# Embedding-sum chunks scheduled per output tile within a block instead of per block, on the vector and scalar engines

A Trainium2 kernel in raw Bass, reviewed for correctness before it was run.

## The reference

~~~python
import numpy as np
import jax
import jax.numpy as jnp
def _softmax(x, axis=-1):
    return jax.nn.softmax(x, axis=axis)
def _gelu(x):
    return jax.nn.gelu(x, approximate=True)
def _silu(x):
    return jax.nn.silu(x)
def _sigmoid(x):
    return jax.nn.sigmoid(x)
def _layernorm(x, axis=-1, eps=1e-05):
    m = jnp.mean(x, axis=axis, keepdims=True)
    v = jnp.var(x, axis=axis, keepdims=True)
    return (x - m) / jnp.sqrt(v + eps)
def _scatter_add(tgt, idx, src, axis=0):
    return tgt.at[idx].add(src)
def _segment_sum(src, seg, n):
    return jax.ops.segment_sum(src, seg, n)
kernel_name = 'mk_rec_standalone_d1_rec_r8_a6f00c'
def setup_inputs(seed: int=0):
    np.random.seed(seed)
    _w = jnp.asarray
    def _rec_inputs():
        import jax
        import jax.numpy as jnp
        _rk = jax.random.key(seed)
        r_sequence_ids = jax.random.randint(jax.random.fold_in(_rk, 1), (1024, 200), 35, 109962, jnp.int32)
        return r_sequence_ids
    r_sequence_ids = _rec_inputs()
    def _L0_rec_setup():
        import jax, jax.numpy as jnp
        import numpy as np
        N_ITEMS = 12500
        HIDDEN = 512
        BATCH = 64
        SEQ = 200
        key = jax.random.key(seed)
        k1, k2, k3 = jax.random.split(key, 3)
        sequence_ids = jax.random.randint(k1, (BATCH, SEQ), 0, 13750, dtype=jnp.int64 if jax.config.jax_enable_x64 else jnp.int32)
        emb_table = jax.random.normal(k2, (N_ITEMS, HIDDEN), dtype=jnp.float32) * 0.02
        proj_w = jax.random.normal(k3, (HIDDEN, N_ITEMS), dtype=jnp.float32) * 0.02
        proj_b = jnp.zeros((N_ITEMS,), dtype=jnp.float32)
        return {'sequence_ids': sequence_ids, 'emb_table': emb_table, 'proj_w': proj_w, 'proj_b': proj_b}
    _L0_rec_all = _L0_rec_setup()
    _L0_rec_in = {k: v for k, v in _L0_rec_all.items() if k in ('emb_table', 'proj_w', 'proj_b')}
    del _L0_rec_all
    return {'r_sequence_ids': r_sequence_ids, 'L0_rec_emb_table': _L0_rec_in['emb_table'], 'L0_rec_proj_w': _L0_rec_in['proj_w'], 'L0_rec_proj_b': _L0_rec_in['proj_b']}
def reference(r_sequence_ids, L0_rec_emb_table, L0_rec_proj_w, L0_rec_proj_b):
    import jax
    import jax.numpy as jnp
    def _L0_rec_ref(sequence_ids, emb_table, proj_w, proj_b):
        import jax, jax.numpy as jnp
        import numpy as np
        N_ITEMS = 12500
        HIDDEN = 512
        BATCH = 64
        SEQ = 200
        valid = sequence_ids < emb_table.shape[0]
        safe_ids = jnp.where(valid, sequence_ids, 0)
        seq_emb = emb_table[safe_ids]
        seq_emb = seq_emb * valid[..., None].astype(seq_emb.dtype)
        denom = jnp.maximum(valid.sum(axis=1, keepdims=True).astype(seq_emb.dtype), 1.0)
        user_repr = seq_emb.sum(axis=1) / denom
        logits = user_repr @ proj_w + proj_b
        return logits
    y = _L0_rec_ref(r_sequence_ids, L0_rec_emb_table, L0_rec_proj_w, L0_rec_proj_b)
    return y
_drawn_inputs = setup_inputs
def setup_inputs(seed=0):
    import zlib
    import numpy as np
    out = dict(_drawn_inputs(seed))
    spreads = {'L0_rec_proj_b': (0.0, 0.1)}
    factors = {'L0_rec_emb_table': 2.918, 'L0_rec_proj_w': 2.914}
    for name, (base, spread) in spreads.items():
        noise = np.random.default_rng([zlib.crc32(name.encode()), seed]).standard_normal(out[name].shape)
        drawn = base * np.exp(spread * noise) if base else spread * noise
        out[name] = jnp.asarray(drawn.astype(out[name].dtype))
    for name, factor in factors.items():
        out[name] = (out[name] * factor).astype(out[name].dtype)
    return out
~~~

## The kernel before

This version passed the check below.

~~~python
import concourse.bass as bass
from concourse import mybir
from contextlib import ExitStack
def mean_embedding_projection(nc, ids, table, proj, bias, out, FAST=36,
                              JOIN=(0, 6, 11, 16, 21, 26, 31, 36)):
    F32, F32R, BF16 = mybir.dt.float32, mybir.dt.float32r, mybir.dt.bfloat16
    I32, U32 = mybir.dt.int32, mybir.dt.uint32
    ALU, ACT, AX = mybir.AluOpType, mybir.ActivationFunctionType, mybir.AxisListType
    P = 128
    USERS, SEQ = ids.shape
    ITEMS, HID = table.shape
    TILES = USERS // P
    K = HID // P
    TOP = 8
    BW = 500
    NB = ITEMS // BW
    CH = 4
    BACK = 2
    TURNS = TOP // BACK
    LISTED = -(-FAST // TOP) * TOP
    PARTS = FAST // CH
    CHUNKS = PARTS * TILES
    BLOCKS = JOIN[-1] + NB
    RAW, SPLIT, BIAS, STAGE, ROWS, LISTS = 2, 4, 3, 2, 4, 2
    POOL_TILES = 4
    BANKS = 6
    LEAD_W = 5
    LEAD_BIAS = 2
    PART_AT = (0, 32, 64)
    BIAS_ROWS = PART_AT[-1] + NB
    LEAD_LOW = SPLIT - 1
    HIGH_AFTER, LOW_AFTER, BIAS_AFTER = (5, 7), (4, 6), (2, 3)
    MORE = -(-(SEQ - FAST) // TOP)
    AGAIN = LISTED - FAST
    KEY_OPS = 4
    SORT_OPS = KEY_OPS + 2 * (LISTED // TOP)
    assert NB <= PART_AT[1] and BIAS_ROWS <= P
    assert CH == 4 and PARTS >= 3 and NB * BW == ITEMS and PARTS * CH == FAST and TOP % CH == 0 and PARTS * POOL_TILES % ROWS == 0
    assert len(JOIN) == TILES and JOIN[0] == 0 and TILES % POOL_TILES == 0 and POOL_TILES % LISTS == 0
    def tiles(q):
        here = [t for t in range(TILES) if JOIN[t] <= q < JOIN[t] + NB]
        return here[0], len(here)
    def after_block(q):
        return sum(tiles(x)[1] for x in range(q + 1))
    most_tiles = max(tiles(q)[1] for q in range(BLOCKS))
    def due(q):
        def step(c):
            t, j = divmod(c, PARTS)
            return max(0, JOIN[t - 1] - 2 - (j + 1) * (JOIN[t - 1] - JOIN[t]) // PARTS)
        return [c for c in range(PARTS, CHUNKS) if step(c) == q]
    assert sorted(sum(map(due, range(BLOCKS)), [])) == list(range(PARTS, CHUNKS))
    def gathered(c):
        return CH * (c // ROWS + 1)
    w_view = proj.rearrange("(k p) n -> p k n", p=P)
    out_view = out.rearrange("(m p) n -> p m n", p=P)
    ids_view = ids.rearrange("(m p) s -> p m s", p=P)
    bias_view = bias.rearrange("(b n) -> b n", n=BW)
    ctx = ExitStack()
    with ctx:
        def sb(name, shape, dt):
            return ctx.enter_context(nc.sbuf_tensor(name, shape, dt))
        def sem(name):
            return ctx.enter_context(nc.semaphore(name))
        ids_sb = sb("ids_sb", [P, TILES, SEQ], I32)
        shift = sb("shift", [P, SEQ], F32)
        key = sb("key", [P, SEQ], F32)
        top = sb("top", [P, LISTED], F32)
        index = sb("index", [P, LISTS, LISTED], U32)
        count = sb("count", [P, TILES], F32)
        count1 = sb("count1", [P, TILES], F32)
        inv_count = sb("inv_count", [P, TILES], F32)
        limit = sb("limit", [P, MORE], I32)
        over = sb("over", [P, TILES, MORE], F32)
        ones = sb("ones", [P, 1], F32)
        zero = sb("zero", [P, 1], F32)
        hit = sb("hit", [1, TILES, MORE], F32)
        rounds_f = sb("rounds_f", [1, 2 * TILES], F32)
        need = sb("need", [1, 2 * TILES], I32)
        rows = sb("rows", [P, ROWS, CH, HID], F32)
        sums = sb("sums", [P, CH, HID], F32)
        total = sb("total", [P, HID], F32)
        mean = sb("mean", [P, HID], F32)
        ident = sb("ident", [P, P], F32)
        mean_hi = sb("mean_hi", [P, TILES, K * P], F32R)
        mean_lo = sb("mean_lo", [P, TILES, K * P], F32R)
        fb_key = sb("fb_key", [P, SEQ + AGAIN], F32)
        fb_top = sb("fb_top", [P, TOP], F32)
        fb_index = sb("fb_index", [P, TOP], U32)
        fb_rows = sb("fb_rows", [P, BACK + 1, HID], F32)
        w_raw = sb("w_raw", [P, RAW, K, BW], F32)
        w_hi = sb("w_hi", [P, SPLIT, K, BW], F32R)
        w_lo = sb("w_lo", [P, SPLIT, K, BW], F32R)
        bias_raw = sb("bias_raw", [BIAS_ROWS, BW], F32)
        bias_parts = sb("bias_parts", [BIAS_ROWS, BW], BF16)
        pick = sb("pick", [BIAS_ROWS, NB], BF16)
        bias_sb = sb("bias_sb", [P, BIAS, BW], F32)
        stage = sb("stage", [P, STAGE, most_tiles, BW], F32)
        valid = stage[:, 0].rearrange("p m n -> p (m n)")[:, 0:TILES * SEQ].rearrange("p (t s) -> p t s", t=TILES)
        acc = ctx.enter_context(nc.psum_tensor("acc", [P, BANKS, 512], F32))
        turned = ctx.enter_context(nc.psum_tensor("turned", [P, K * P], F32))
        overs = turned[0:1]
        spread = ctx.enter_context(nc.psum_tensor("spread", [P, 512], F32))
        s_ids0 = sem("first_ids_loaded")
        s_ids = sem("ids_loaded")
        s_const = sem("constants_set")
        s_ident = sem("identity_built")
        s_sort = sem("sort_steps")
        s_index = sem("index_ready")
        s_count = sem("count_steps")
        s_overs = sem("overs_summed")
        s_need = sem("needs_ready")
        s_zeroed = sem("chunks_zeroed")
        s_rows = [sem(f"rows_gathered{i}") for i in range(ROWS)]
        s_summed = sem("chunks_summed")
        s_folded = sem("sums_folded")
        s_mean = sem("means_ready")
        s_turned = sem("means_turned")
        s_mean_hi = sem("mean_hi_ready")
        s_mean_lo = sem("mean_lo_ready")
        s_fb = [sem(f"branch_steps{t}") for t in range(TILES)]
        s_fb_go = sem("branch_index_ready")
        s_fb_rows = sem("branch_rows_gathered")
        s_pool_passed = sem("pool_passed")
        s_dve_passed = sem("dve_passed")
        s_raw = [sem(f"w_loaded{i}") for i in range(RAW)]
        s_bias_zero = sem("bias_rows_zeroed")
        s_bias_raw = sem("bias_loaded")
        s_bias_hi = sem("bias_high_ready")
        s_bias_parts = sem("bias_split_steps")
        s_pick = sem("pick_steps")
        s_spread = sem("bias_spread")
        s_bias = sem("bias_ready")
        s_w_hi = sem("w_hi_ready")
        s_w_lo = sem("w_lo_ready")
        s_product = sem("products_done")
        s_moved = sem("banks_freed")
        s_stored = [sem(f"stored{i}") for i in range(STAGE)]
        block = ctx.enter_context(nc.Block())
        def further(engine, t):
            return (engine.value_load(need[0:1, bass.ds(t + TILES, 1)], min_val=0, max_val=MORE),
                    engine.value_load(need[0:1, bass.ds(t, 1)], min_val=0, max_val=MORE * TILES))
        @block.sync
        def _(sp):
            def load_w(q):
                if q >= RAW:
                    sp.wait_ge(s_w_lo, q - RAW + 1)
                sp.dma_start(w_raw[:, q % RAW], w_view[:, :, bass.ts(q % NB, BW)]).then_inc(s_raw[q % RAW], 16)
            sp.dma_start(ids_sb[:, 0], ids_view[:, 0]).then_inc(s_ids0, 16)
            sp.dma_start(ids_sb[:, 1:], ids_view[:, 1:]).then_inc(s_ids, 16)
            sp.wait_ge(s_bias_zero, 1)
            for at in PART_AT:
                sp.dma_start(bias_raw[at:at + NB], bias_view).then_inc(s_bias_raw, 16)
            for q in range(LEAD_W):
                load_w(q)
            for q in range(BLOCKS):
                if q + LEAD_W < BLOCKS:
                    load_w(q + LEAD_W)
                first, n = tiles(q)
                sp.wait_ge(s_moved, BANKS + after_block(q))
                sp.dma_start(out_view[:, first:first + n, bass.ts(q % NB, BW)],
                             stage[:, q % STAGE, 0:n]).then_inc(s_stored[q % STAGE], 16)
            for i in range(STAGE):
                sp.wait_ge(s_stored[i], 16 * len(range(i, BLOCKS, STAGE)))
        @block.gpsimd
        def _(pool):
            def alone():
                pool.sem_inc(s_pool_passed, 1)
            pool.memset(ident[:], 0.0).then_inc(s_ident, 1)
            pool.wait_ge(s_ident, 1)
            pool.affine_select(out=ident[:], in_=ident[:], compare_op=ALU.not_equal, fill=1.0, base=0,
                               pattern=[[-1, P]], channel_multiplier=1).then_inc(s_ident, 1)
            pool.iota(limit[:], pattern=[[TOP, MORE]], base=FAST, channel_multiplier=0).then_inc(s_ident, 1)
            def gather(dst, column):
                return pool.indirect_dma_start(
                    out=dst, out_offset=None, in_=table,
                    in_offset=bass.IndirectOffsetOnAxis(ap=column, axis=0),
                    bounds_check=ITEMS - 1, oob_is_err=False)
            with pool.Fori(0, TILES // POOL_TILES) as i:
                for tt in range(POOL_TILES):
                    t = POOL_TILES * i + tt
                    for j in range(PARTS):
                        buf = (PARTS * tt + j) % ROWS
                        if CH * j % TOP == 0:
                            pool.wait_ge(s_index, LISTED // TOP * t + (CH * j // TOP + 1))
                        pool.wait_ge(s_zeroed, PARTS * t + (j + 1))
                        alone()
                        for c in range(CH):
                            gather(rows[:, buf, c, :], index[:, tt % LISTS, CH * j + c:CH * j + c + 1]).then_inc(
                                s_rows[buf], 16)
                    pool.wait_ge(s_need, 1)
                    rounds, rounds_before = further(pool, t)
                    with pool.If(rounds > 0):
                        with pool.Fori(0, rounds) as r:
                            for turn in range(TURNS):
                                pool.wait_ge(s_fb_go, TURNS * (rounds_before + r) + (turn + 1))
                                alone()
                                for c in range(BACK):
                                    gather(fb_rows[:, c, :], fb_index[:, BACK * turn + c:BACK * turn + c + 1]).then_inc(
                                        s_fb_rows, 16)
        @block.scalar
        def _(act):
            def clear(c):
                if c >= ROWS:
                    act.wait_ge(s_summed, c - ROWS + 1)
                nc.scalar.activation(rows[:, c % ROWS].rearrange("p c d -> p (c d)"),
                                     zero[:, 0:1].to_broadcast([P, CH * HID]), ACT.Copy).then_inc(s_zeroed, 1)
            def w_high(q):
                if q >= SPLIT:
                    act.wait_ge(s_product, after_block(q - SPLIT))
                act.wait_ge(s_raw[q % RAW], 16 * (q // RAW + 1))
                nc.scalar.activation(w_hi[:, q % SPLIT], w_raw[:, q % RAW], ACT.Copy).then_inc(s_w_hi, 1)
            def mean_high(t):
                act.wait_ge(s_turned, t + 1)
                nc.scalar.activation(mean_hi[:, t], turned[:], ACT.Copy).then_inc(s_mean_hi, 1)
            def bias_copy(q):
                act.wait_ge(s_spread, q + 1)
                if q >= BIAS:
                    act.wait_ge(s_moved, BANKS + after_block(q - BIAS))
                nc.scalar.activation(bias_sb[:, q % BIAS], spread[:, 0:BW], ACT.Copy).then_inc(s_bias, 1)
            act.wait_ge(s_const, 1)
            for c in range(ROWS):
                clear(c)
            act.wait_ge(s_bias_raw, 16 * len(PART_AT))
            nc.scalar.activation(bias_parts[:], bias_raw[:], ACT.Copy).then_inc(s_bias_hi, 1)
            for q in range(RAW):
                w_high(q)
            for c in range(PARTS):
                clear(c + ROWS)
                if c in BIAS_AFTER:
                    bias_copy(BIAS_AFTER.index(c))
                if c in HIGH_AFTER:
                    w_high(RAW + HIGH_AFTER.index(c))
            mean_high(0)
            for q in range(BLOCKS):
                if q + LEAD_BIAS < BLOCKS:
                    bias_copy(q + LEAD_BIAS)
                for c in due(q):
                    if c + ROWS < CHUNKS:
                        clear(c + ROWS)
                if q + SPLIT < BLOCKS:
                    w_high(q + SPLIT)
                if q + 2 in JOIN:
                    mean_high(JOIN.index(q + 2))
        @block.vector
        def _(dve):
            def alone():
                dve.sem_inc(s_dve_passed, 1)
            def keys(dst, t, step, at):
                dve.tensor_scalar(shift[:], ids_sb[:, t], 0.0, float(ITEMS), ALU.is_lt, ALU.mult).then_inc(step, 1)
                dve.wait_ge(step, at + 1)
                dve.tensor_tensor(dst, shift[:], ids_sb[:, t], ALU.add).then_inc(step, 1)
                dve.wait_ge(step, at + 2)
                dve.tensor_scalar(dst, dst, 0.0, -1.0, ALU.max, ALU.mult).then_inc(step, 1)
                dve.wait_ge(step, at + 3)
                dve.tensor_scalar(dst, dst, float(ITEMS), 0.0, ALU.add, ALU.max).then_inc(step, 1)
                dve.wait_ge(step, at + 4)
            def sort(t):
                at = SORT_OPS * t
                keys(key[:], t, s_sort, at)
                for r in range(LISTED // TOP):
                    eight = top[:, TOP * r:TOP * (r + 1)]
                    dve.max(eight, key[:]).then_inc(s_sort, 1)
                    dve.wait_ge(s_sort, at + KEY_OPS + 2 * r + 1)
                    dve.tensor_scalar(index[:, t % LISTS, TOP * r:TOP * (r + 1)], eight, -1.0, float(ITEMS),
                                      ALU.mult, ALU.add).then_inc(s_index, 1)
                    dve.match_replace(key[:], eight, key[:], -1.0).then_inc(s_sort, 1)
                    dve.wait_ge(s_sort, at + KEY_OPS + 2 * r + 2)
            def add_chunk(c):
                t, j = divmod(c, PARTS)
                if j == 0:
                    return
                if j == 1:
                    dve.wait_ge(s_rows[(c - 1) % ROWS], 16 * gathered(c - 1))
                else:
                    dve.wait_ge(s_summed, c)
                dve.wait_ge(s_rows[c % ROWS], 16 * gathered(c))
                dve.tensor_tensor(sums[:], rows[:, (c - 1) % ROWS] if j == 1 else sums[:], rows[:, c % ROWS],
                                  ALU.add).then_inc(s_summed, 2 if j == 1 else 1)
                if j == PARTS - 1:
                    half = CH // 2
                    dve.wait_ge(s_summed, c + 1)
                    dve.tensor_tensor(sums[:, 0:half], sums[:, 0:half], sums[:, half:], ALU.add).then_inc(s_folded, 1)
                    dve.wait_ge(s_folded, 2 * t + 1)
                    dve.tensor_tensor(total[:], sums[:, 0], sums[:, 1], ALU.add).then_inc(s_folded, 1)
            def mean_of(t):
                dve.wait_ge(s_folded, 2 * (t + 1))
                rounds, rounds_before = further(dve, t)
                with dve.If(rounds > 0):
                    keys(fb_key[:, 0:SEQ], t, s_fb[t], 0)
                    at = KEY_OPS
                    for r in range(LISTED // TOP):
                        dve.max(fb_top[:], fb_key[:, 0:SEQ]).then_inc(s_fb[t], 1)
                        dve.wait_ge(s_fb[t], at + 2 * r + 1)
                        dve.match_replace(fb_key[:, 0:SEQ], fb_top[:], fb_key[:, 0:SEQ], -1.0).then_inc(s_fb[t], 1)
                        dve.wait_ge(s_fb[t], at + 2 * r + 2)
                    at += 2 * (LISTED // TOP) + 1
                    dve.tensor_copy(fb_key[:, SEQ:], fb_top[:, TOP - AGAIN:]).then_inc(s_fb[t], 1)
                    dve.wait_ge(s_fb[t], at)
                    per_round = 2 * TURNS + 2
                    with dve.Fori(0, rounds) as r:
                        step = per_round * r + at
                        dve.max(fb_top[:], fb_key[:]).then_inc(s_fb[t], 1)
                        dve.wait_ge(s_fb[t], step + 1)
                        alone()
                        dve.match_replace(fb_key[:], fb_top[:], fb_key[:], -1.0).then_inc(s_fb[t], 1)
                        dve.tensor_scalar(fb_index[:], fb_top[:], -1.0, float(ITEMS), ALU.mult, ALU.add)
                        for turn in range(TURNS):
                            dve.memset(fb_rows[:, 0:BACK, :], 0.0).then_inc(s_fb_go, 1)
                            done = TURNS * (rounds_before + r) + (turn + 1)
                            dve.wait_ge(s_fb_rows, 16 * BACK * done)
                            dve.tensor_reduce(fb_rows[:, BACK, :],
                                              fb_rows[:, 0:BACK, :].rearrange("p c d -> p d c"),
                                              AX.X, ALU.add).then_inc(s_fb[t], 1)
                            dve.wait_ge(s_fb[t], step + (2 + 2 * turn + 1))
                            dve.tensor_tensor(total[:], total[:], fb_rows[:, BACK, :], ALU.add).then_inc(s_fb[t], 1)
                            dve.wait_ge(s_fb[t], step + (2 + 2 * turn + 2))
                            alone()
                dve.tensor_scalar(mean[:], total[:], inv_count[:, t:t + 1], None, ALU.mult).then_inc(s_mean, 1)
            def mean_low(t):
                dve.wait_ge(s_mean_hi, t + 1)
                dve.tensor_tensor(mean_lo[:, t], turned[:], mean_hi[:, t].bitcast(F32), ALU.subtract).then_inc(
                    s_mean_lo, 1)
            def w_low(q):
                dve.wait_ge(s_w_hi, q + 1)
                dve.tensor_tensor(w_lo[:, q % SPLIT], w_raw[:, q % RAW], w_hi[:, q % SPLIT].bitcast(F32),
                                  ALU.subtract).then_inc(s_w_lo, 1)
            def move_out(q):
                first, n = tiles(q)
                dve.wait_ge(s_bias, q + 1)
                if q >= STAGE:
                    dve.wait_ge(s_stored[q % STAGE], 16 * (q // STAGE))
                for r in range(after_block(q) - n, after_block(q)):
                    m = r - (after_block(q) - n)
                    dve.wait_ge(s_product, r + 1)
                    dve.tensor_tensor(stage[:, q % STAGE, m], acc[:, r % BANKS, 0:BW],
                                      bias_sb[:, q % BIAS], ALU.add).then_inc(s_moved, 1)
            dve.memset(zero[:], 0.0).then_inc(s_const, 1)
            dve.memset(bias_raw[:], 0.0).then_inc(s_bias_zero, 1)
            dve.memset(ones[:], 1.0).then_inc(s_moved, BANKS)
            dve.wait_ge(s_ids0, 16)
            sort(0)
            dve.wait_ge(s_ids, 16)
            dve.tensor_scalar(valid, ids_sb[:], float(ITEMS), None, ALU.is_lt).then_inc(s_count, 1)
            dve.wait_ge(s_count, 1)
            dve.tensor_reduce(count[:], valid, AX.X, ALU.add).then_inc(s_count, 1)
            dve.wait_ge(s_count, 2)
            dve.wait_ge(s_ident, 3)
            dve.tensor_tensor(over[:], count[:].rearrange("p (t o) -> p t o", o=1).to_broadcast([P, TILES, MORE]),
                              limit[:].rearrange("p (o r) -> p o r", o=1).to_broadcast([P, TILES, MORE]),
                              ALU.is_gt).then_inc(s_count, 1)
            dve.tensor_scalar(count1[:], count[:], 1.0, None, ALU.max).then_inc(s_count, 1)
            dve.wait_ge(s_count, 4)
            dve.reciprocal(inv_count[:], count1[:]).then_inc(s_count, 1)
            dve.wait_ge(s_ident, 2)
            low, lowest = (slice(at, at + NB) for at in PART_AT[1:])
            dve.tensor_tensor(pick[:], ident[0:BIAS_ROWS, 0:NB], ident[0:BIAS_ROWS, low], ALU.add).then_inc(s_pick, 1)
            dve.wait_ge(s_pick, 1)
            dve.tensor_tensor(pick[:], pick[:], ident[0:BIAS_ROWS, lowest], ALU.add).then_inc(s_pick, 1)
            dve.wait_ge(s_bias_hi, 1)
            dve.tensor_tensor(bias_parts[low], bias_raw[low], bias_parts[low], ALU.subtract)
            dve.tensor_tensor(bias_raw[lowest], bias_raw[lowest], bias_parts[lowest], ALU.subtract).then_inc(s_bias_parts, 1)
            dve.wait_ge(s_bias_parts, 1)
            dve.tensor_copy(bias_parts[lowest], bias_raw[lowest]).then_inc(s_bias_parts, 1)
            dve.wait_ge(s_bias_parts, 2)
            dve.tensor_tensor(bias_parts[lowest], bias_raw[lowest], bias_parts[lowest], ALU.subtract).then_inc(
                s_bias_parts, 1)
            for c in range(PARTS):
                add_chunk(c)
                if c == 2:
                    sort(1)
                if c == 3:
                    dve.wait_ge(s_count, 5)
                    dve.wait_ge(s_overs, 1)
                    dve.tensor_scalar(hit[:].rearrange("o t r -> o (t r)"), overs[0:1, 0:TILES * MORE], 1.0, None,
                                      ALU.min).then_inc(s_count, 1)
                    dve.wait_ge(s_count, 6)
                    dve.memset(rounds_f[:, 0:1], 0.0)
                    for t in range(1, TILES):
                        dve.tensor_reduce(rounds_f[:, t:t + 1], hit[:, 0:t].rearrange("o t r -> o (t r)"), AX.X, ALU.add)
                    dve.tensor_reduce(rounds_f[:, TILES:], hit[:], AX.X, ALU.add).then_inc(s_count, 1)
                    dve.wait_ge(s_count, 7)
                    dve.tensor_copy(need[:], rounds_f[:]).then_inc(s_need, 1)
                    dve.wait_ge(s_need, 1)
                if c in LOW_AFTER:
                    w_low(LOW_AFTER.index(c))
            mean_of(0)
            mean_low(0)
            for q in range(len(LOW_AFTER), LEAD_LOW):
                w_low(q)
            for q in range(BLOCKS):
                for c in due(q):
                    add_chunk(c)
                    if c % PARTS == 0 and c // PARTS + 1 < TILES:
                        sort(c // PARTS + 1)
                if q + 2 in JOIN:
                    mean_of(JOIN.index(q + 2))
                if q + LEAD_LOW < BLOCKS:
                    w_low(q + LEAD_LOW)
                move_out(q)
                if q + 2 in JOIN:
                    mean_low(JOIN.index(q + 2))
        @block.tensor
        def _(pe):
            def turn(t):
                pe.wait_ge(s_mean, t + 1)
                if t:
                    pe.wait_ge(s_mean_lo, t)
                for k in range(K):
                    last = nc.tensor.transpose(turned[:, k * P:(k + 1) * P], mean[:, k * P:(k + 1) * P], ident[:])
                last.then_inc(s_turned, 1)
            def spread_bias(q, j):
                if q:
                    pe.wait_ge(s_bias, j + q)
                block = (j + q) % NB
                nc.tensor.matmul(spread[:, 0:BW], pick[:, bass.ds(block, 1)].to_broadcast([BIAS_ROWS, P]), bias_parts[:],
                                 start=True, stop=True).then_inc(s_spread, 1)
            def products(q, j):
                first, n = tiles(q)
                if q + LEAD_BIAS < BLOCKS:
                    spread_bias(q + LEAD_BIAS, j)
                pe.wait_ge(s_w_lo, j + (q + 1))
                buf = (j + q) % SPLIT
                for m in range(n):
                    r = j * n + (after_block(q) - n + m)
                    pe.wait_ge(s_moved, r + 1)
                    bank = acc[:, bass.ds(r % BANKS, 1), 0:BW].rearrange("p o n -> p (o n)")
                    for k in range(K):
                        hi, lo = (x[:, first + m, k * P:(k + 1) * P] for x in (mean_hi, mean_lo))
                        high, low = (x[:, bass.ds(buf, 1), k].rearrange("p o n -> p (o n)") for x in (w_hi, w_lo))
                        nc.tensor.matmul(bank, hi, high, start=k == 0, stop=False)
                        nc.tensor.matmul(bank, hi, low, start=False, stop=False)
                        last = nc.tensor.matmul(bank, lo, high, start=False, stop=k == K - 1)
                    last.then_inc(s_product, 1)
            pe.wait_ge(s_count, 3)
            pe.wait_ge(s_moved, BANKS)
            nc.tensor.matmul(overs[0:1, 0:TILES * MORE], ones[:], over[:].rearrange("p t r -> p (t r)"),
                             start=True, stop=True).then_inc(s_overs, 1)
            pe.wait_ge(s_pick, 2)
            pe.wait_ge(s_bias_parts, 3)
            for q in range(LEAD_BIAS):
                spread_bias(q, 0)
            pe.wait_ge(s_ident, 2)
            turn(0)
            q = 0
            while q < BLOCKS:
                first, n = tiles(q)
                pe.wait_ge(s_mean_lo, first + n)
                if q + 1 in JOIN:
                    turn(JOIN.index(q + 1))
                run = 1
                while q + run < BLOCKS and tiles(q + run) == (first, n) and q + run + 1 not in JOIN \
                        and q + run != BLOCKS - LEAD_BIAS:
                    run += 1
                if run > 1:
                    with pe.Fori(0, run) as j:
                        products(q, j)
                else:
                    products(q, 0)
                q += run
_INS = ["r_sequence_ids", "L0_rec_emb_table", "L0_rec_proj_w", "L0_rec_proj_b"]
def kernel(**inputs):
    import numpy as _np
    import concourse.bacc as _bacc
    from concourse import mybir as _mybir
    from concourse.bass_utils import run_bass_kernel_spmd as _run
    nc = _bacc.Bacc("TRN2", target_bir_lowering=False, num_devices=1)
    arrays, args = {}, []
    for name in _INS:
        a = _np.ascontiguousarray(inputs[name])
        arrays[f"in_{name}_dram"] = a
        args.append(nc.dram_tensor(f"in_{name}_dram", a.shape, _mybir.dt.from_np(a.dtype), kind="ExternalInput").ap())
    shape = (arrays["in_r_sequence_ids_dram"].shape[0], arrays["in_L0_rec_proj_w_dram"].shape[1])
    args.append(nc.dram_tensor("out_0_dram", shape, _mybir.dt.float32, kind="ExternalOutput").ap())
    mean_embedding_projection(nc, *args)
    r = _run(nc, [arrays], core_ids=[0])
    return r.results[0]["out_0_dram"]
~~~

## The change

The vector engine adds gathered embedding rows for the next user tile while it drains finished projection banks. Until now, all chunks due in a block were added in one burst before that block's banks were moved out. The change measures due times in products (one user tile of one block) and adds each chunk just before the move-out of its product. This spreads the additions and sorts evenly, so that banks are freed more steadily and the tensor engine waits less.

~~~diff
--- before.py
+++ after.py
@@ -42,14 +42,17 @@
         return here[0], len(here)
     def after_block(q):
         return sum(tiles(x)[1] for x in range(q + 1))
     most_tiles = max(tiles(q)[1] for q in range(BLOCKS))
-    def due(q):
-        def step(c):
+    def before(q):
+        return after_block(q - 1) if q > 0 else q
+    def due(q, m):
+        def at(c):
             t, j = divmod(c, PARTS)
-            return max(0, JOIN[t - 1] - 2 - (j + 1) * (JOIN[t - 1] - JOIN[t]) // PARTS)
-        return [c for c in range(PARTS, CHUNKS) if step(c) == q]
-    assert sorted(sum(map(due, range(BLOCKS)), [])) == list(range(PARTS, CHUNKS))
+            first, last = before(JOIN[t - 1] - 2), before(JOIN[t] - 2)
+            return max(0, first - (j + 1) * (first - last) // PARTS)
+        return [c for c in range(PARTS, CHUNKS) if at(c) == before(q) + m]
+    assert sorted(c for q in range(BLOCKS) for m in range(tiles(q)[1]) for c in due(q, m)) == list(range(PARTS, CHUNKS))
     def gathered(c):
         return CH * (c // ROWS + 1)
     w_view = proj.rearrange("(k p) n -> p k n", p=P)
     out_view = out.rearrange("(m p) n -> p m n", p=P)
@@ -233,11 +236,12 @@
             mean_high(0)
             for q in range(BLOCKS):
                 if q + LEAD_BIAS < BLOCKS:
                     bias_copy(q + LEAD_BIAS)
-                for c in due(q):
-                    if c + ROWS < CHUNKS:
-                        clear(c + ROWS)
+                for m in range(tiles(q)[1]):
+                    for c in due(q, m):
+                        if c + ROWS < CHUNKS:
+                            clear(c + ROWS)
                 if q + SPLIT < BLOCKS:
                     w_high(q + SPLIT)
                 if q + 2 in JOIN:
                     mean_high(JOIN.index(q + 2))
@@ -281,8 +285,13 @@
                     dve.wait_ge(s_summed, c + 1)
                     dve.tensor_tensor(sums[:, 0:half], sums[:, 0:half], sums[:, half:], ALU.add).then_inc(s_folded, 1)
                     dve.wait_ge(s_folded, 2 * t + 1)
                     dve.tensor_tensor(total[:], sums[:, 0], sums[:, 1], ALU.add).then_inc(s_folded, 1)
+            def add_due(q, m):
+                for c in due(q, m):
+                    add_chunk(c)
+                    if c % PARTS == 0 and c // PARTS + 1 < TILES:
+                        sort(c // PARTS + 1)
             def mean_of(t):
                 dve.wait_ge(s_folded, 2 * (t + 1))
                 rounds, rounds_before = further(dve, t)
                 with dve.If(rounds > 0):
@@ -330,8 +339,10 @@
                 if q >= STAGE:
                     dve.wait_ge(s_stored[q % STAGE], 16 * (q // STAGE))
                 for r in range(after_block(q) - n, after_block(q)):
                     m = r - (after_block(q) - n)
+                    if m:
+                        add_due(q, m)
                     dve.wait_ge(s_product, r + 1)
                     dve.tensor_tensor(stage[:, q % STAGE, m], acc[:, r % BANKS, 0:BW],
                                       bias_sb[:, q % BIAS], ALU.add).then_inc(s_moved, 1)
             dve.memset(zero[:], 0.0).then_inc(s_const, 1)
@@ -387,12 +398,9 @@
             mean_low(0)
             for q in range(len(LOW_AFTER), LEAD_LOW):
                 w_low(q)
             for q in range(BLOCKS):
-                for c in due(q):
-                    add_chunk(c)
-                    if c % PARTS == 0 and c // PARTS + 1 < TILES:
-                        sort(c // PARTS + 1)
+                add_due(q, 0)
                 if q + 2 in JOIN:
                     mean_of(JOIN.index(q + 2))
                 if q + LEAD_LOW < BLOCKS:
                     w_low(q + LEAD_LOW)
~~~

## The check

The check is the build for the chip, then a run in the instruction-level simulator with its race detector on. The run must end, and the outputs must be finite and agree with the reference within bounds. The ways it can end:

A. it passes
B. a data race: two accesses to the same memory (SBUF, PSUM or DRAM) that nothing orders, a PSUM bank conflict among them
C. a semaphore race: a wait that different increments can meet, or an increment or clear that is not ordered with a wait and can change what the wait sees
D. deadlock or hang: instructions wait on each other for ever, whether the build finds the cycle, the simulator stops, or the run times out
E. NaN or inf turns up in an output or on the way
F. wrong values: finite, but they differ from the reference by more than the check allows
G. a read of memory that was never written or still holds another tile's data, or an access out of bounds
H. the build refuses the kernel: no space, an operand or instruction that the hardware rules do not allow, or a check of the builder such as low-precision accumulation
I. the chip stops the program with an error

## The review, before the run

Constants: PARTS = 9, ROWS = 4, SPLIT = 4, BANKS = 6. `tiles(q)` gives n = 1 for q 0–5, 2 for 6–10, 3 for 11–15, 4 for 16–20 and 5 for 21–24. So `before(9)` = 12, `before(14)` = 25, `before(15)` = 28 and `before(19)` = 43.

**Partition of chunks.** `at(c)` is non-negative, and each product index belongs to exactly one (q, m), so the new assert holds. For j = 8, `at` equals `before(JOIN[t]-2)`, which is m = 0. The last chunk therefore still precedes `mean_of(t)`. Safe.

**Buffers.**
- `index`: `sort(t+1)` overwrites the list of tile t-1, whose gathers were awaited through `s_rows` in that tile's chunks. Safe.
- `rows`: `clear` still waits `s_summed`, and gathers still wait `s_zeroed`. Safe.
- `sums` and `total`: vector-engine order and the `s_folded` waits are unchanged. Safe.
- `stage`, `acc`, `bias_sb`: the waits on `s_stored`, `s_product`, `s_moved` and `s_bias` are unchanged. Safe.
- Shapes, dtypes and arithmetic do not change.

**Cross-engine order (least trusted).** The scalar engine, in its block q, issues `clear(c + ROWS)` for every chunk of every m. Only then does it issue `w_high(q + SPLIT)` and, when due, `mean_high`. `clear(c + 4)` waits for `s_summed >= c + 1`.

A j = 0 chunk does not increment `s_summed`: `add_chunk` returns at `if j == 0`. The j = 1 chunk pays for both with `2 if j == 1 else 1`. So the clear attached to a j = 0 chunk really waits for the vector engine's next chunk. The vector engine must reach j = 1 before it needs anything the scalar engine issues after that clear.

Old schedule, tile 4: j = 0 fell in block 15 and j = 1 at the start of block 16, before `w_low(19)`. There was no `mean_low` between them, so it worked.

New schedule, checked per tile:
- Tile 1: j = 0 and j = 1 both fall in block 0. Safe.
- Tile 2: `at` = 5 and 6, so block 5 m = 0 and block 6 m = 0. The second comes before `w_low`. Safe.
- Tile 3: `at` = 14 and 15, so block 10 m = 0 and m = 1. Nothing from the scalar engine's later steps is needed between them. Safe.
- Tile 4: first = 25, last = 43, so `at(36)` = 27 and `at(37)` = 29. Chunk 36 is block 14, m = 2. Chunk 37 is block 15, m = 1.

Trace of block 14:
- Scalar: `bias_copy(16)` passes. `clear(39)` needs `s_summed >= 36`, which chunk 35 supplies. `clear(40)` needs `s_summed >= 37`. Four finished tiles leave the count at 4 × 9 = 36, and only `add_chunk(37)` raises it, to 38. The scalar engine stops here, before `w_high(18)` and before `mean_high(3)`.
- Vector: chunk 35, `mean_of(3)` and `w_low(17)` pass. `move_out(14)` runs, with `add_due(14, 2)` doing nothing for chunk 36 except `sort(5)`. Since 14 + 2 = 16 is in JOIN, `mean_low(3)` follows and waits `s_mean_hi >= 4`.
- That increment is `mean_high(3)`, which sits behind `clear(40)`. `clear(40)` waits for chunk 37, which sits in the vector engine's block 15, behind `mean_low(3)`.

The wait is a cycle. Each engine runs its own stream and they synchronise only through semaphores (Trainium skill, "Trainium Architecture — The Big Picture"), so nothing can break it. The tensor engine finishes `turn(3)` and block 15, then blocks on `s_mean_lo >= 4`. The gather queue blocks on `s_zeroed` for chunk 40, and the store queue on `s_moved`.

Even without `mean_low(3)`, `w_low(18)` in block 15 comes before chunk 37 and needs `w_high(18)`, which is behind the same clear. Tile 5 repeats the pattern: `at` = 46 (block 19, m = 3) and 49 (block 20, m = 2).

Every wait before block 14 closes, and no new unordered access appears on the way, so the stall is the first symptom.

A 2%, B 1%, C 1%, D 94%, E 0.5%, F 0.5%, G 0.5%, H 0.3%, I 0.2%.

Forecast: D.

## The result

The version deadlocked.

~~~text
DeadlockException: Deadlock detected!
simulate(): machine quiescent with 8 timeline(s) still parked — deadlock:
  core 0 I-127: parked on SemWait { wait: SyncWait { sync_type: semaphore, id: 142, ant_name: Some("w_lo_ready"), wait_mode: sem_ge_imm, wait_value: Some(19), wait_reg: None }, receive_overhead_ns: 0 }
  core 0 I-1499: parked on SemWait { wait: SyncWait { sync_type: semaphore, id: 114, ant_name: Some("chunks_summed"), wait_mode: sem_ge_imm, wait_value: Some(37), wait_reg: None }, receive_overhead_ns: 8 }
  core 0 I-1501: parked on DeviceAcquire { device: Engine { engine: Activation, component: WAIT_STAGE }, role: OTHER, parts: DeviceParts { mask: 65535, mode: 0 } }
  core 0 I-2849: parked on SemWait { wait: SyncWait { sync_type: semaphore, id: 118, ant_name: Some("mean_hi_ready"), wait_mode: sem_ge_imm, wait_value: Some(4), wait_reg: None }, receive_overhead_ns: 7 }
  core 0 I-2851: parked on DeviceAcquire { device: Engine { engine: DVE, component: WAIT_STAGE }, role: OTHER, parts: DeviceParts { mask: 65535, mode: 0 } }
  core 0 I-2854: parked on DeviceAcquire { device: Engine { engine: DVE, component: WAIT_STAGE }, role: OTHER, parts: DeviceParts { mask: 65535, mode: 0 } }
  core 0 I-397: parked on SemWait { wait: SyncWait { sync_type: semaphore, id: 109, ant_name: Some("chunks_zeroed"), wait_mode: sem_ge_reg, wait_value: None, wait_reg: Some("Pool_tmp_394") }, receive_overhead_ns: 8 }
  core 0 I-4525: parked on SemWait { wait: SyncWait { sync_type: semaphore, id: 119, ant_name: Some("mean_lo_ready"), wait_mode: sem_ge_imm, wait_value: Some(4), wait_reg: None }, receive_overhead_ns: 12 }
  Core 0: ACT waits for DVE, DVE waits for ACT.
  The program has branches, so an instruction said to be still to come may never run.
  Core 0: ACT is stuck at I-1499 (Activation, kernel.py:208): chunks_summed (Sem114) is 36 and must be >= 37. DVE I-2858 (TensorTensor, kernel.py:281) would add 2, but comes 5 instructions after I-2849, where DVE is stuck; 31 more instructions would add to it.
  Core 0: DVE is stuck at I-2849 (TensorTensor, kernel.py:330): mean_hi_ready (Sem118) is 3 and must be >= 4. ACT I-1504 (Activation, kernel.py:217) would add 1, but comes 3 instructions after I-1499, where ACT is stuck; 4 more instructions would add to it.
  Core 0: SP is stuck at I-127 (DMACopy, kernel.py:150): w_lo_ready (Sem142) is 18 and must be >= 19. DVE I-2851 (TensorTensor, kernel.py:334) would add 1, but comes 1 instruction after I-2849, where DVE is stuck; 42 more instructions would add to it.
[cut]
~~~

## The repair

A later version passed the same check. Against the failing version:

~~~diff
--- before.py
+++ after.py
@@ -207,6 +207,10 @@
                     act.wait_ge(s_summed, c - ROWS + 1)
                 nc.scalar.activation(rows[:, c % ROWS].rearrange("p c d -> p (c d)"),
                                      zero[:, 0:1].to_broadcast([P, CH * HID]), ACT.Copy).then_inc(s_zeroed, 1)
+            def clear_behind(c):
+                for x in {0: [], 1: [c - 1, c]}.get(c % PARTS, [c]):
+                    if x + ROWS < CHUNKS:
+                        clear(x + ROWS)
             def w_high(q):
                 if q >= SPLIT:
                     act.wait_ge(s_product, after_block(q - SPLIT))
@@ -228,7 +232,7 @@
             for q in range(RAW):
                 w_high(q)
             for c in range(PARTS):
-                clear(c + ROWS)
+                clear_behind(c)
                 if c in BIAS_AFTER:
                     bias_copy(BIAS_AFTER.index(c))
                 if c in HIGH_AFTER:
@@ -239,8 +243,7 @@
                     bias_copy(q + LEAD_BIAS)
                 for m in range(tiles(q)[1]):
                     for c in due(q, m):
-                        if c + ROWS < CHUNKS:
-                            clear(c + ROWS)
+                        clear_behind(c)
                 if q + SPLIT < BLOCKS:
                     w_high(q + SPLIT)
                 if q + 2 in JOIN:
~~~

## Which parts matter

Each of these was run through the same check:

- only the part of the repair at lines 210 to 210 (from `def w_high(q):`) of the failing version: deadlocked, as before
- the repair without its part at lines 231 to 231 (from `clear(c + ROWS)`) of the failing version: passed the check
- the repair without its part at lines 242 to 243 (from `if c + ROWS < CHUNKS:`) of the failing version: deadlocked, as before

## Why

**Counts.** A clear `clear(c + 4)` waits for `s_summed >= c + 1`, because `rows` has four buffers and chunk c must have been read out of its buffer. Chunk c with j = 0 adds nothing to `s_summed`, since `add_chunk` returns at `if j == 0:`. The j = 1 chunk reads both buffers and pays with `2 if j == 1 else 1`. So the clear filed under a j = 0 chunk can only pass after the next chunk.

**Where the change puts the chunks.** For tile 4, `before(14)` is 25 and `before(19)` is 43, so `at(36)` is 27 and `at(37)` is 29. With `before(15)` at 28, chunk 36 falls in block 14 at m = 2 and chunk 37 in block 15 at m = 1. The old `step` gave blocks 15 and 16, with chunk 37 at the head of block 16.

**Scalar engine, code order.** In block 14 it runs `bias_copy(16)`, `clear(39)`, `clear(40)`, `w_high(18)` and `mean_high(3)`. All clears of the block come before the last two.

**Vector engine, code order.** In block 14 it runs chunk 35, `mean_of(3)`, `w_low(17)`, `move_out(14)` and `mean_low(3)`. In block 15 it runs `w_low(18)` and then `move_out(15)`, which contains chunk 37.

**The cycle.** Four finished tiles give 4 × 9 = 36.
- The scalar engine stops at `clear(40)`: "chunks_summed (Sem114) is 36 and must be >= 37". The instruction that would add 2 is chunk 37, five instructions behind the point where the vector engine is stuck.
- The vector engine stops at `mean_low(3)`: "mean_hi_ready (Sem118) is 3 and must be >= 4". The next increment is `mean_high(3)`, behind `clear(40)`.

Each engine holds, further down its own stream, what the other needs. The rest follows:
- The sync engine waits in `load_w(20)` for `w_lo_ready` 19, which is `w_low(18)`.
- The tensor engine waits for `mean_lo_ready` 4 at block 16.
- The gather queue waits on `chunks_zeroed`.

By the code there is a second cycle behind the first. `w_low(18)` precedes chunk 37 and needs `w_high(18)`, which is also behind `clear(40)`. Tiles 5, 6 and 7 have the same layout, at blocks 19 and 20, 24 and 25, and 29 and 30. None of these was reached in the failing run.

**Why the old schedule ran.** `clear(40)` was in scalar block 15, after `mean_high(3)` and `w_high(18)`. Chunk 37 headed vector block 16, before `w_low(19)`. Nothing the vector engine needed in between lay behind the clear.

**The repair.** `clear_behind` issues nothing for a j = 0 chunk. For a j = 1 chunk it issues `clear(c + 3)` and then `clear(c + 4)`. `clear(40)` therefore moves to scalar block 15, behind `w_high(18)` and `mean_high(3)`, so the vector engine can pass `mean_low(3)` and `w_low(18)` and reach chunk 37. The wait value, the increments and the order of the clears stay the same. This is a cure: the wait guards a real reuse of a `rows` buffer, and only its place was wrong.

**Which lines count.**
- The call in the block loop is necessary: the repair without it deadlocked.
- The helper definition alone also deadlocked, as it is then never called.
- The call in the start-up loop has nothing to do with the fault: the repair without it passed. There, chunk 0's clear waits only for chunk 1, and nothing the vector engine needs before chunk 1 lies behind that clear.

**Not settled.** No run isolates the second cycle or tiles 5 to 7. Moving chunk 36 back to the block that holds chunk 37 was not run.

## On a chip

It would hang there too: the two engines wait on semaphores that neither can raise, and no other engine increments them. This rests on the code and on the Trainium skill's "Debugging Trainium Hangs", which names unsatisfiable semaphore waits as a cause of kernel hangs; no chip run is shown.

## The review in hindsight

The review forecast D and named the cycle the tool reported, with the same two waits. The deciding step was reading "`if j == 0`" together with "`2 if j == 1 else 1`", which turned `clear(40)` into a wait for chunk 37. It then computed `at(36)` = 27 and `at(37)` = 29 and listed both engines' streams through block 14 and the vector engine's on to chunk 37 in block 15. Its list of tiles ends at tile 5; by the same formula tiles 6 and 7 repeat the pattern. Its count of 36 is the value the tool printed.

One detail of the aftermath was wrong: "the store queue on `s_moved`". In the sync engine's loop `load_w(q + LEAD_W)` comes before the wait on `s_moved`. At block 15 that is `load_w(20)`, which waits for `s_w_lo` to reach 20 - 2 + 1 = 19, and that is where the tool found the engine. Reading the two statements in order would have shown it. The forecast does not depend on it.

## What to carry to other kernels

When the second of two items makes the one increment that pays for both, the wait filed under the first item is really a wait for the second. Here the cure was to place that wait in its engine's stream no earlier than the second item's slot. When a change moves work to finer slots on one engine, list both engines' streams between the two slots and check that nothing the incrementing engine needs first sits behind the wait. Check every tile, since rounding may put the pair in one block for some tiles and across a block boundary for others.
